# A change to a kernel

A Trainium2 kernel in Tile. Each change is traced through the code before it is run; then its result is given, and at the end why.

## The inputs

From the reference program:

~~~python
kernel_name = 'mk_prb_d1_jaxref_r2_cbaa89'
_drawn_inputs = setup_inputs
def setup_inputs(seed: int=0):
    np.random.seed(seed)
    _w = jnp.asarray
    def _L0_attn_setup():
        import jax, jax.numpy as jnp
        import numpy as np
        import math
        D_MODEL = 512
        NUM_HEADS = 16
        D_HEAD = D_MODEL // NUM_HEADS
        N_FREQ = D_HEAD // 2 + 1
        COMPRESSION_RATIO = 0.5
        def _spectral_filter(t, mask):
            tf = jnp.fft.rfft(t, axis=-1)
            tf = tf * mask
            return jnp.fft.irfft(tf, n=t.shape[-1], axis=-1).astype(t.dtype)
        key = jax.random.key(seed)
        k_x, k_qkv, k_out, k_b, k_m = jax.random.split(key, 5)
        B, S = (2, 1024)
        x = jax.random.normal(k_x, (B, S, D_MODEL), dtype=jnp.float32)
        w_qkv = jax.random.normal(k_qkv, (D_MODEL, 3 * D_MODEL), dtype=jnp.float32) / math.sqrt(D_MODEL)
        w_out = jax.random.normal(k_out, (D_MODEL, D_MODEL), dtype=jnp.float32) / math.sqrt(D_MODEL)
        b_out = jax.random.normal(k_b, (D_MODEL,), dtype=jnp.float32) * 0.01
        init_logit = math.log(COMPRESSION_RATIO / (1.0 - COMPRESSION_RATIO))
        mask_logits = init_logit + 0.1 * jax.random.normal(k_m, (N_FREQ,), dtype=jnp.float32)
        return {'x': x, 'w_qkv': w_qkv, 'w_out': w_out, 'b_out': b_out, 'mask_logits': mask_logits}
    _L0_attn_in = _L0_attn_setup()
    def _L0_ffn_setup():
        import jax, jax.numpy as jnp
        import numpy as np
        EXPERT_NUM = 8
        CAPACITY = 100
        key = jax.random.key(seed)
        k1, k2, k3 = jax.random.split(key, 3)
        B, S, H, E = (8, 1024, 512, EXPERT_NUM)
        x = jax.random.normal(k1, (B, S, H), dtype=jnp.float32)
        w_gate = jax.random.normal(k2, (H, E), dtype=jnp.float32) * 0.02
        w_expert = jax.random.normal(k3, (H, H), dtype=jnp.float32) * 0.02
        b_expert = jnp.zeros((H,), dtype=jnp.float32)
        return {'x': x, 'w_gate': w_gate, 'w_expert': w_expert, 'b_expert': b_expert}
    _L0_ffn_in = _L0_ffn_setup()
    _d = {'L0_attn_x': _L0_attn_in['x'], 'L0_attn_w_qkv': _L0_attn_in['w_qkv'], 'L0_attn_w_out': _L0_attn_in['w_out'], 'L0_attn_b_out': _L0_attn_in['b_out'], 'L0_attn_mask_logits': _L0_attn_in['mask_logits'], 'L0_ffn_w_gate': _L0_ffn_in['w_gate'], 'L0_ffn_w_expert': _L0_ffn_in['w_expert'], 'L0_ffn_b_expert': _L0_ffn_in['b_expert']}
    _x0 = _d['L0_attn_x']
    _d['L0_attn_x'] = jax.random.normal(jax.random.fold_in(jax.random.key(seed), 1), (4, 2048, 512), dtype=_x0.dtype)
    del _x0
    return _d
def setup_inputs(seed=0):
    import zlib
    import numpy as np
    out = dict(_drawn_inputs(seed))
    spreads = {'L0_ffn_b_expert': (0.0, 0.8)}
    factors = {'L0_attn_b_out': 6.026, 'L0_attn_mask_logits': 49.429, 'L0_ffn_w_gate': 6.028}
    for name, (base, spread) in spreads.items():
        noise = np.random.default_rng([zlib.crc32(name.encode()), seed]).standard_normal(out[name].shape)
        drawn = base * np.exp(spread * noise) if base else spread * noise
        out[name] = jnp.asarray(drawn.astype(out[name].dtype))
    for name, factor in factors.items():
        out[name] = (out[name] * factor).astype(out[name].dtype)
    return out
~~~

## The kernel

This version passes the check below.

~~~python
import itertools
import math
from contextlib import ExitStack
from types import SimpleNamespace
import numpy as np
import concourse.bass as bass
import concourse.tile as tile
from concourse import mybir
from concourse._compat import with_exitstack
F32 = mybir.dt.float32
BF16 = mybir.dt.bfloat16
I32 = mybir.dt.int32
AF = mybir.ActivationFunctionType
ALU = mybir.AluOpType
AX = mybir.AxisListType
PSUM = bass.MemoryType.PSUM
DRAM = bass.MemoryType.DRAM
B, S, DM = 4, 2048, 512
H, DH = 16, 32
NF = DH // 2 + 1
E, CAP = 8, 100
P = 128
NT = S // P
NR = DM // P
HG = P // DH
NG = H // HG
QB = 512
NQ = S // QB
TQ = QB // P
SLOTS = E * CAP
ST = -(-SLOTS // P)
NTAB = 4
FAR = 1 << 20
EPS = 1e-5
SCALE = 1.0 / math.sqrt(DH)
WIN = 2
NW = NT // WIN
MAX_AHEAD = 40
def shape_constants():
    d = np.arange(DH)
    angle = 2.0 * np.pi * np.outer(np.arange(NF), d) / DH
    waves = np.concatenate([np.cos(angle), np.sin(angle)])
    waves[[NF, 2 * NF - 1]] = 0.0
    weight = np.full(NF, 2.0 / DH)
    weight[[0, NF - 1]] = 1.0 / DH
    weighted = waves * np.concatenate([weight, weight])[:, None]
    freq = np.stack([np.tile(weighted, (1, P // DH)), np.tile(waves, (1, P // DH))], axis=1)
    i = np.arange(P)
    eye = np.eye(P)
    upto = i[:, None] <= i[None, :]
    same_head = i[:, None] // DH == i[None, :] // DH
    square = np.stack([eye, upto, same_head], axis=1)
    falling = np.broadcast_to(E - np.arange(E), (P, E))
    token = np.arange(NT)[None, :] * P + i[:, None]
    return {
        "c_freq": freq.astype(np.float32),
        "c_square": square.astype(np.float32),
        "c_falling": np.ascontiguousarray(falling, dtype=np.float32),
        "c_token": token.astype(np.float32),
    }
class InOrder:
    def __init__(self, tc, engine):
        self.tc, self.engine = tc, engine
    def __getattr__(self, name):
        act = getattr(self.engine, name)
        def pinned(*args, **kwargs):
            before = len(self.tc.nc.cur_bb.bb.instructions)
            done = act(*args, **kwargs)
            if "dma_start" in name:
                every = self.tc.nc.cur_bb.bb.instructions
                mine = [i for i in every[before:] if i.engine == done.ins.engine and i is not done.ins]
                last = next(i for i in reversed(every[:before]) if i.engine == done.ins.engine)
                for ins in mine:
                    self.tc.add_manual_dep(
                        ins,
                        last.name,
                        mybir.DependencyInfo(mybir.DependencyClass.NoSync, mybir.DependencyReason.DATA),
                        reason="in order",
                    )
                    last = ins
            return self.tc.keep_in_program_order(done)
        return pinned
@with_exitstack
def attention_and_top1_experts(ctx: ExitStack, tc: tile.TileContext, a: dict, out: bass.AP):
    nc = tc.nc
    x = a["L0_attn_x"].rearrange("b (g t p) d -> b g p t d", t=TQ, p=P)
    o = out.rearrange("b (g t p) d -> b g p t d", t=TQ, p=P)
    w_qkv = a["L0_attn_w_qkv"].rearrange("(r p) n -> p r n", p=P)
    const = ctx.enter_context(tc.tile_pool(name="const", bufs=1))
    rows = a["L0_attn_x"].rearrange("b s d -> (b s) d")
    out_rows = out.rearrange("b s d -> (b s) d")
    dram1 = ctx.enter_context(tc.tile_pool(name="dram1", bufs=1, space=DRAM))
    scratch = ctx.enter_context(tc.tile_pool(name="scratch", bufs=2, space=DRAM))
    psum = ctx.enter_context(tc.tile_pool(name="psum", bufs=1, space=PSUM))
    array = psum.tile([P, 8, QB], F32, name="array")
    turns = itertools.cycle(range(8))
    def bank():
        return array[:, next(turns), :]
    def joined(i, j):
        if j == i + 1:
            return [(slice(0, 2), array[:, i : i + 2, :])]
        return [(slice(0, 1), array[:, i : i + 1, :]), (slice(1, 2), array[:, j : j + 1, :])]
    freq = const.tile([2 * NF, 2, P], F32, name="freq")
    nc.scalar.dma_start(out=freq, in_=a["c_freq"])
    square = const.tile([P, 3, P], F32, name="square")
    nc.scalar.dma_start(out=square, in_=a["c_square"])
    ident, upto, same_head = (square[:, j, :] for j in range(3))
    falling = const.tile([P, E], F32, name="falling")
    nc.scalar.dma_start(out=falling, in_=a["c_falling"])
    token = const.tile([P, NT], F32, name="token")
    nc.scalar.dma_start(out=token, in_=a["c_token"])
    mask = const.tile([2 * NF, 1], F32, name="mask")
    logit_col = a["L0_attn_mask_logits"].rearrange("(f o) -> f o", o=1)
    nc.scalar.dma_start(out=mask[0:NF], in_=logit_col)
    nc.scalar.dma_start(out=mask[NF : 2 * NF], in_=logit_col)
    ones = const.tile([P, P], F32, name="ones")
    nc.gpsimd.memset(ones, 1.0)
    ones_b = const.tile([P, P], BF16, name="ones_b")
    nc.gpsimd.memset(ones_b, 1.0)
    eps = const.tile([P, 1], F32, name="eps")
    nc.gpsimd.memset(eps, EPS)
    carry = const.tile([P, E], F32, name="carry")
    nc.gpsimd.memset(carry, 0.0)
    seq = ctx.enter_context(tc.tile_pool(name="seq", bufs=1))
    qkv = ctx.enter_context(tc.tile_pool(name="qkv", bufs=2))
    weights = ctx.enter_context(tc.tile_pool(name="weights", bufs=2))
    chunks = ctx.enter_context(tc.tile_pool(name="chunks", bufs=2))
    probs_pool = ctx.enter_context(tc.tile_pool(name="probs", bufs=2))
    work = ctx.enter_context(tc.tile_pool(name="work", bufs=2))
    small = ctx.enter_context(tc.tile_pool(name="small", bufs=1))
    def chunk(name):
        tag, bufs = ("y", 1) if name == "y" else ("xs", None)
        return chunks.tile([P, TQ, DM], F32, tag=tag, name=name, bufs=bufs)
    def probs(odd):
        name = "odd" if odd else "even"
        return probs_pool.tile([P, 2, 2, QB], F32, tag=name, name=name, bufs=2 if odd else 3)
    wd = [dram1.tile([P, NR, 3, P], F32, name=f"wd{c}") for c in range(NG)]
    raw = {}
    for s in range(2):
        for g in range(NR // 2):
            if g == 0:
                both = probs(s == 1)
            raw[s, g] = both[:, g]
            nc.scalar.dma_start(out=raw[s, g], in_=w_qkv[:, 2 * g : 2 * g + 2, s * DM : (s + 1) * DM])
    for c in range(NG):
        cols = slice(2 * DM + c * P, 2 * DM + (c + 1) * P)
        nc.scalar.dma_start(out=wd[c][:, :, 2, :], in_=w_qkv[:, :, cols])
    nc.scalar.activation(mask, mask, AF.Sigmoid)
    masked = work.tile([P, DM], F32, tag="num", name="masked")[0 : 2 * NF, 0:P]
    nc.vector.tensor_scalar(masked, freq[:, 0, :], mask[:, 0:1], None, ALU.mult)
    pf = bank()[:, 0:P]
    nc.tensor.matmul(pf, lhsT=masked, rhs=freq[:, 1, :], start=True, stop=True)
    filt = work.tile([P, DM], F32, tag="den", name="filt", bufs=1)[:, 0:P]
    nc.vector.tensor_tensor(filt, pf, same_head, ALU.mult)
    on = SimpleNamespace(tensor=nc.tensor, vector=nc.vector, scalar=nc.scalar, gpsimd=nc.gpsimd)
    def filter_weights(c):
        for s in range(2):
            pt, pw = bank(), bank()
            for r in range(NR):
                on.tensor.transpose(
                    pt[:, r * P : (r + 1) * P], raw[s, r // 2][:, r % 2, c * P : (c + 1) * P], ident
                )
            if s == 0:
                both = probs(c == 1)
            wt = both[:, s]
            on.scalar.copy(wt[:, 0, :], pt)
            for r in range(NR):
                at = slice(r * P, (r + 1) * P)
                on.tensor.matmul(pw[:, at], lhsT=wt[:, 0, at], rhs=filt, start=True, stop=True)
            on.scalar.copy(wt[:, 1, :], pw)
            nc.sync.dma_start(out=wd[c][:, :, s, :], in_=wt[:, 1, :].rearrange("p (r n) -> p r n", r=NR))
    xnT = seq.tile([P, NR, S], F32, name="xnT")
    def token_stage(b):
        stats = small.tile([P, NT, 6], F32, name="stats")
        mv = small.tile([P, NT, 2], F32, name="mv")
        rstd = small.tile([P, NT], F32, name="rstd")
        shift = small.tile([P, NT], F32, name="shift")
        held = {}
        def load(n, name="xs"):
            held[n] = chunk(name)
            nc.sync.dma_start(out=held[n], in_=x[b, n])
        def measure(i):
            on.vector.bn_stats(stats[:, i, :], held[i // TQ][:, i % TQ, :])
            on.vector.bn_aggr(mv[:, i, :], stats[:, i, :])
        def bias(i):
            row = held[i // TQ][:, i % TQ, :]
            on.gpsimd.tensor_tensor(row, row, b_out, ALU.add)
        def first_sums(n):
            nc.sync.dma_start(out=o[b, n], in_=held[n])
        def scale(first=0, last=NT):
            at = slice(first, last)
            on.scalar.activation(rstd[:, at], mv[:, at, 1], AF.Sqrt, bias=eps[:, 0:1])
            on.vector.reciprocal(rstd[:, at], rstd[:, at])
            on.gpsimd.tensor_tensor(shift[:, at], mv[:, at, 0], rstd[:, at], ALU.mult)
            on.gpsimd.tensor_scalar(shift[:, at], shift[:, at], -1.0, None, ALU.mult)
        def normalize(i):
            xn = held[i // TQ][:, i % TQ, :]
            on.scalar.activation(xn, xn, AF.Identity, bias=shift[:, i : i + 1], scale=rstd[:, i : i + 1])
        def turn(i):
            for j in (i, i + 1):
                px = bank()
                xn = held[j // TQ][:, j % TQ, :]
                for r in range(NR):
                    on.tensor.transpose(px[:, r * P : (r + 1) * P], xn[:, r * P : (r + 1) * P], ident)
                on.scalar.copy(xnT[:, :, j * P : (j + 1) * P], px.rearrange("p (r n) -> p r n", r=NR))
        logits = small.tile([P, NT, E], F32, name="logits")
        def score(n):
            if n > 0:
                pg = bank()
                for t in range(TQ):
                    on.tensor.transpose(
                        pg[:, t * E : (t + 1) * E], held["byx"][0:E, t * P : (t + 1) * P], ident[0:E, 0:E]
                    )
                on.vector.tensor_copy(
                    logits[:, (n - 1) * TQ : n * TQ, :], pg[:, 0 : TQ * E].rearrange("p (t e) -> p t e", e=E)
                )
            if n < NQ:
                pg = bank()
                for r in range(NR):
                    on.tensor.matmul(
                        pg[0:E, :],
                        lhsT=w_gate[:, r, :],
                        rhs=xnT[:, r, n * QB : (n + 1) * QB],
                        start=(r == 0),
                        stop=(r == NR - 1),
                    )
                held["byx"] = work.tile([P, QB], F32, tag="byx", name="byx", bufs=1)
                on.scalar.copy(held["byx"][0:E, :], pg[0:E, :])
        full = [P, NT, E]
        probs = small.tile(full, F32, name="probs")
        gate = small.tile([P, NT], F32, name="gate")
        first = small.tile([P, NT], F32, name="first")
        top = small.tile([P, NT], F32, name="top")
        total = small.tile([P, NT], F32, name="total")
        slot = small.tile([P, NT], I32, name="slot")
        entry = small.tile([P, NT, 2], F32, name="entry")
        chosen = small.tile(full, F32, name="chosen")
        placed = small.tile(full, F32, name="placed")
        count = small.tile([P, NT], F32, name="count")
        over = small.tile([P, NT], F32, name="over")
        def wide(row):
            return row.unsqueeze(2).to_broadcast(full)
        def below_top():
            on.vector.reduce_max(top, logits, axis=AX.X)
            on.gpsimd.tensor_tensor(probs, logits, wide(top), ALU.subtract)
            on.scalar.activation(probs, probs, AF.Exp)
        def divide():
            on.vector.reduce_sum(total, probs, axis=AX.X)
            on.vector.reciprocal(total, total)
            on.gpsimd.tensor_tensor(probs, probs, wide(total), ALU.mult)
        def best():
            on.vector.reduce_max(gate, probs, axis=AX.X)
            on.vector.tensor_tensor(chosen, probs, wide(gate), ALU.is_equal)
        def ranked():
            on.gpsimd.tensor_tensor(chosen, chosen, falling.unsqueeze(1).to_broadcast(full), ALU.mult)
        def first_best():
            on.vector.reduce_max(first, chosen, axis=AX.X)
            on.vector.tensor_tensor(chosen, chosen, wide(first), ALU.is_equal)
        def place():
            pp = bank()[:, 0 : NT * E]
            on.tensor.matmul(pp, lhsT=upto, rhs=chosen.rearrange("p i e -> p (i e)"), start=True, stop=False)
            before = carry.unsqueeze(1).to_broadcast(full)
            on.tensor.matmul(pp.rearrange("p (i e) -> p i e", e=E), lhsT=ones, rhs=before, start=False, stop=False)
            for i in range(NT - 1):
                later = NT - 1 - i
                on.tensor.matmul(
                    pp[:, (i + 1) * E :].rearrange("p (i e) -> p i e", e=E),
                    lhsT=ones,
                    rhs=chosen[:, i : i + 1, :].to_broadcast([P, later, E]),
                    start=False,
                    stop=(later == 1),
                )
            on.vector.tensor_tensor(placed, pp.rearrange("p (i e) -> p i e", e=E), chosen, ALU.mult)
        def carry_on():
            here = small.tile([P, E], F32, name="here")
            on.vector.reduce_sum(here, chosen.rearrange("p i e -> p e i"), axis=AX.X)
            on.gpsimd.tensor_tensor(carry, carry, here, ALU.add)
        def locate():
            on.vector.reduce_sum(count, placed, axis=AX.X)
            on.gpsimd.tensor_scalar(over, count, float(CAP), float(FAR), ALU.is_gt, ALU.mult)
            on.gpsimd.tensor_tensor(count, count, over, ALU.add)
        def note():
            on.gpsimd.tensor_scalar(over, first, -float(CAP), float(SLOTS - 1), ALU.mult, ALU.add)
            on.gpsimd.tensor_tensor(count, count, over, ALU.add)
            on.gpsimd.tensor_copy(slot, count)
            on.gpsimd.tensor_scalar(entry[:, :, 0], token, float(b * S), None, ALU.add)
            on.gpsimd.tensor_copy(entry[:, :, 1], gate)
        def enter(i):
            on.gpsimd.indirect_dma_start(
                tables[i % NTAB],
                bass.IndirectOffsetOnAxis(ap=slot[:, i : i + 1], axis=0),
                entry[:, i, :],
                None,
                bounds_check=SLOTS - 1,
                oob_is_err=False,
            )
        route = [lambda n=n: score(n) for n in range(NQ + 1)]
        route += [below_top, divide, best, ranked, first_best, place, carry_on, locate, note]
        route += [lambda i=i: enter(i) for i in range(NT)]
        return load, measure, scale, normalize, turn, route, bias, first_sums
    qs, ks, vs = {}, {}, {}
    wg, wo = {}, {}
    def load_qkv_weights(k):
        wg[k] = weights.tile([P, NR, 3, P], F32, name="wg")
        nc.sync.dma_start(out=wg[k], in_=wd[k % NG])
    def load_out_weights(k):
        c = k % NG
        wo[k] = weights.tile([P, DM], F32, name="wo")
        nc.sync.dma_start(out=wo[k], in_=a["L0_attn_w_out"][c * P : (c + 1) * P, :])
    def columns(out, lhsT, rhs, **flags):
        for h in range(HG):
            at = slice(DH * h, DH * (h + 1))
            on.tensor.matmul(out[at], lhsT=lhsT[:, at], rhs=rhs, **flags)
    def query_key(k, n, s):
        cols = slice(n * QB, (n + 1) * QB)
        pq = bank()
        for r in range(NR):
            columns(pq, wg[k][:, r, s, :], xnT[:, r, cols], start=(r == 0), stop=(r == NR - 1))
        if s == 0:
            qs[k, n] = qkv.tile([P, QB], F32, tag="q", name="q", bufs=5)
            on.scalar.copy(qs[k, n], pq)
        else:
            if n == 0:
                ks[k] = qkv.tile([P, S], F32, tag="k", name="k")
            on.scalar.copy(ks[k][:, cols], pq)
    def value(k, n):
        if n == 0:
            vs[k] = qkv.tile([P, NT, P], F32, tag="v", name="v")
        pv = bank()
        for t in range(TQ):
            i = n * TQ + t
            tok = slice(t * P, (t + 1) * P)
            for r in range(NR):
                columns(
                    pv[:, tok],
                    xnT[:, r, i * P : (i + 1) * P],
                    wg[k][:, r, 2, :],
                    start=(r == 0),
                    stop=(r == NR - 1),
                )
        on.scalar.copy(vs[k][:, n * TQ : (n + 1) * TQ, :], pv.rearrange("p (t d) -> p t d", t=TQ))
    def projections(k):
        order = [(query_key, 0, 1), (query_key, 0, 0)]
        order += [(query_key, n, 1) for n in range(1, NQ)] + [(query_key, 1, 0)]
        order += [(value, n) for n in range(NQ)] + [(query_key, n, 0) for n in range(2, NQ)]
        return [lambda f=f, at=at: f(k, *at) for f, *at in order]
    stream = [
        (k, n, m, t, u)
        for k in range(B * NG)
        for n in range(NQ)
        for m in range(NQ)
        for t in range(TQ)
        for u in (1, 0)
    ]
    parts, negms = {}, {}
    full_blocks = []
    def max_matmuls(item, half):
        k, n, m, t, u = item
        for h in range(2):
            at = DH * (2 * u + h)
            on.tensor.matmul(
                array[:, half[h], :],
                lhsT=qs[k, n][at : at + DH, t * P : (t + 1) * P],
                rhs=ks[k][at : at + DH, m * QB : (m + 1) * QB],
                start=True,
                stop=True,
            )
    def max_reduce(item, half):
        k, n, m, t, u = item
        if (k, n) not in parts:
            parts[k, n] = small.tile([P, HG, TQ, NQ], F32, name="part", bufs=2)
        for heads, scored in joined(*half):
            part = parts[k, n][:, 2 * u : 2 * u + 2, t, m]
            on.vector.reduce_max(part[:, heads], scored, axis=AX.X)
        if (m, t, u) == (NQ - 1, TQ - 1, 0):
            full_blocks.append((k, n))
    negs = {}
    def max_negate(k, n):
        negs[k, n] = small.tile([P, HG * TQ], F32, name="neg")
        part = parts.pop((k, n)).rearrange("p h t m -> p (h t) m")
        on.vector.tensor_reduce(negs[k, n], part, AX.X, ALU.max, negate=True)
    def max_close(k, n):
        pn = bank()[0 : HG * TQ, 0:P]
        on.tensor.matmul(pn, lhsT=negs.pop((k, n)), rhs=ident, start=True, stop=True)
        rest = small.tile([HG * TQ, P], F32, name="rest")
        row = small.tile([HG * TQ, 3, P], BF16, name="row", bufs=2)
        on.scalar.copy(rest, pn)
        on.gpsimd.tensor_copy(row[:, 0, :], rest)
        for i in (1, 2):
            on.gpsimd.tensor_tensor(rest, rest, row[:, i - 1, :], ALU.subtract)
            on.gpsimd.tensor_copy(row[:, i, :], rest)
        negms[k, n] = qkv.tile([P, QB], BF16, tag="negm", name="negm", bufs=3)
        for i in range(3):
            nc.sync.dma_start(out=negms[k, n][i::DH, :], in_=row[:, i, :])
    taken = {}
    def expert_steps():
        def begin():
            w_exp = chunk("w_exp")
            nc.sync.dma_start(out=w_exp, in_=a["L0_ffn_w_expert"].rearrange("(r p) n -> p r n", p=P))
            b_exp = work.tile([P, DM], F32, tag="b_exp", name="b_exp", bufs=1)
            nc.sync.dma_start(out=b_exp, in_=a["L0_ffn_b_expert"].partition_broadcast(P))
            entries = small.tile([P, NTAB, ST, 2], F32, name="entries")
            for i, table in enumerate(tables):
                nc.sync.dma_start(out=entries[:, i], in_=table.rearrange("(t p) c -> p t c", p=P))
            entry = small.tile([P, ST, 2], F32, name="entry1")
            for i, op in enumerate((ALU.min, ALU.max)):
                on.vector.tensor_reduce(
                    entry[:, :, i], entries[:, :, :, i].rearrange("p n t -> p t n"), AX.X, op
                )
            who = small.tile([P, ST], I32, name="who")
            on.vector.tensor_copy(who, entry[:, :, 0])
            xg = [chunk("xg"), small.tile([P, ST - TQ, DM], F32, name="xg1")]
            for half in xg:
                on.gpsimd.memset(half, 0.0)
            mv = small.tile([P, ST, 2], F32, name="mv1")
            index = [bass.IndirectOffsetOnAxis(ap=who[:, i : i + 1], axis=0) for i in range(ST)]
            bound = {"bounds_check": B * S - 1, "oob_is_err": False}
            taken.update(mv=mv, w_exp=w_exp, b_exp=b_exp, entry=entry, index=index, bound=bound, xg=xg)
        def row(i):
            return taken["xg"][i // TQ][:, i % TQ, :]
        def fetch(i):
            on.gpsimd.indirect_dma_start(row(i), None, rows, taken["index"][i], **taken["bound"])
        def measure(i):
            stats = small.tile([P, 6], F32, name="stats1")
            on.vector.bn_stats(stats, row(i))
            on.vector.bn_aggr(taken["mv"][:, i, :], stats)
        def scale():
            rstd = small.tile([P, ST], F32, name="rstd1")
            on.scalar.activation(rstd, taken["mv"][:, :, 1], AF.Sqrt, bias=eps[:, 0:1])
            on.vector.reciprocal(rstd, rstd)
            shift = small.tile([P, ST], F32, name="shift1")
            on.gpsimd.tensor_tensor(shift, taken["mv"][:, :, 0], rstd, ALU.mult)
            on.gpsimd.tensor_scalar(shift, shift, -1.0, None, ALU.mult)
            taken.update(rstd=rstd, shift=shift)
        def expert(i):
            if i >= 2:
                at = slice(i - 2, i - 1)
                pe = bank()
                for r in range(NR):
                    on.tensor.matmul(
                        pe,
                        lhsT=taken["xt"][:, r * P : (r + 1) * P],
                        rhs=taken["w_exp"][:, r, :],
                        start=(r == 0),
                        stop=(r == NR - 1),
                    )
                on.vector.tensor_tensor(row(i - 2), pe, taken["b_exp"], ALU.add)
            if 1 <= i <= ST:
                px = bank()
                for r in range(NR):
                    on.tensor.transpose(px[:, r * P : (r + 1) * P], row(i - 1)[:, r * P : (r + 1) * P], ident)
                taken["xt"] = work.tile([P, QB], F32, tag="byx", name="xt", bufs=1)
                on.scalar.copy(taken["xt"], px)
            if i >= 2:
                on.scalar.activation(row(i - 2), row(i - 2), AF.Copy, scale=taken["entry"][:, at, 1])
            if i < ST:
                at = slice(i, i + 1)
                on.scalar.activation(
                    row(i), row(i), AF.Identity, bias=taken["shift"][:, at], scale=taken["rstd"][:, at]
                )
        return begin, fetch, measure, scale, expert
    def gather_row(i):
        taken["sum"] = work.tile([P, DM], F32, tag="byx", name="yg", bufs=1)
        on.gpsimd.indirect_dma_start(taken["sum"], None, out_rows, taken["index"][i], **taken["bound"])
    def add_row(i):
        row = taken["xg"][i // TQ][:, i % TQ, :]
        on.gpsimd.tensor_tensor(row, row, taken["sum"], ALU.add)
    def scatter_row(i):
        row = taken["xg"][i // TQ][:, i % TQ, :]
        on.gpsimd.indirect_dma_start(out_rows, taken["index"][i], row, None, **taken["bound"])
    def scores(k, n, j, u, half):
        for h in range(2):
            at = DH * (2 * u + h)
            on.tensor.matmul(
                half[h],
                lhsT=ks[k][at : at + DH, j * P : (j + 1) * P],
                rhs=qs[k, n][at : at + DH, :],
                start=False,
                stop=True,
            )
    def shift(k, n, u, half):
        for h in range(2):
            at = DH * (2 * u + h)
            on.tensor.matmul(
                half[h],
                lhsT=ones_b[at : at + 3, :],
                rhs=negms[k, n][at : at + 3, :],
                start=True,
                stop=False,
            )
    def four_heads(out, weights, pr, **flags):
        for h in range(HG):
            at = slice(DH * h, DH * (h + 1))
            on.tensor.matmul(out[at], lhsT=weights(at), rhs=pr[:, h // 2, h % 2, :], **flags)
    def products(k, n, j, tile, num):
        po = bank()
        four_heads(po, lambda at: vs[k][:, j, at], tile, start=True, stop=True)
        if j == 0:
            on.scalar.copy(num, po)
        else:
            on.vector.tensor_tensor(num, num, po, ALU.add)
    def row_sums(tiles):
        pf = bank()
        for tile in tiles:
            four_heads(pf, lambda at: ones[:, 0:DH], tile, start=tile is tiles[0], stop=tile is tiles[-1])
        return pf
    def project(k, ot, t):
        pj = bank()
        columns(pj, ot[:, t * P : (t + 1) * P], wo[k], start=True, stop=True)
        return pj
    def close_steps(k, n, num, acc):
        b = k // NG
        held = {}
        def fold():
            den = work.tile([P, QB], F32, tag="den", name="den", bufs=1)
            on.scalar.copy(den, row_sums([acc]))
            held["sums"] = scratch.tile([HG, QB], F32, name="sums")
            nc.sync.dma_start(out=held["sums"], in_=den[0::DH, :])
        def fetch():
            held["few"] = small.tile([P, HG * QB // P], F32, name="few", bufs=2)
            nc.sync.dma_start(out=held["few"], in_=held["sums"].rearrange("h (c e) -> (h c) e", e=HG * QB // P))
        def invert():
            on.vector.reciprocal(held["few"], held["few"])
            held["inverse"] = scratch.tile([HG, QB], F32, name="inverse")
            nc.sync.dma_start(
                out=held["inverse"].rearrange("h (c e) -> (h c) e", e=HG * QB // P), in_=held["few"]
            )
        def spread():
            held["factor"] = work.tile([P, QB], F32, tag="factor", name="factor", bufs=1)
            for h in range(HG):
                nc.sync.dma_start(
                    out=held["factor"][DH * h : DH * (h + 1)], in_=held["inverse"][h].partition_broadcast(DH)
                )
        def divide():
            held["ot"] = work.tile([P, QB], F32, tag="ot", name="ot")
            on.gpsimd.tensor_tensor(held["ot"], num, held["factor"], ALU.mult)
        def result(t):
            if t == 0:
                held["y"] = chunk("y")
            on.scalar.copy(held["y"][:, t, :], project(k, held["ot"], t))
        def add():
            on.gpsimd.dma_start(out=o[b, n], in_=held["y"], accum_op=ALU.add)
        steps = [(2, fold), (3, fetch), (4, invert), (5, spread), (6, divide)]
        return steps + [(7, result, 0), (7, result, 1), (8, result, 2), (8, result, 3), (9, add)]
    def close_last(k, n, num, tiles, y):
        b = k // NG
        pf = row_sums(tiles)
        ot = work.tile([P, QB], F32, tag="ot", name="ot")
        den = work.tile([P, QB], F32, tag="den", name="den", bufs=1)
        for t in range(TQ):
            cols = slice(t * P, (t + 1) * P)
            on.vector.reciprocal(den[:, cols], pf[:, cols])
            on.gpsimd.tensor_tensor(ot[:, cols], num[:, cols], den[:, cols], ALU.mult)
        for t in range(TQ):
            on.vector.tensor_tensor(y[:, t, :], y[:, t, :], project(k, ot, t), ALU.add)
            if t % 2 == 1:
                nc.sync.dma_start(out=o[b, n, :, t - 1 : t + 1, :], in_=y[:, t - 1 : t + 1, :])
    load, measure, scale, normalize, turn, first_route, first_bias, first_sums = token_stage(0)
    for n in range(NQ):
        tiles = range(n * TQ, (n + 1) * TQ)
        load(n, "y" if n == 2 else "xs")
        for i in tiles:
            measure(i)
        scale(tiles[0], tiles[-1] + 1)
        for i in tiles:
            normalize(i)
            if i % 2 == 1:
                turn(i - 1)
        if n == 0:
            filter_weights(0)
            load_qkv_weights(0)
    w_gate = const.tile([P, NR, E], F32, name="w_gate")
    nc.scalar.dma_start(out=w_gate, in_=a["L0_ffn_w_gate"].rearrange("(r p) e -> p r e", p=P))
    b_out = const.tile([P, DM], F32, name="b_out")
    nc.scalar.dma_start(out=b_out, in_=a["L0_attn_b_out"].partition_broadcast(P))
    tables = [dram1.tile([ST * P, 2], F32, name=f"table{i}") for i in range(NTAB)]
    nobody = const.tile([P, ST, 2], F32, name="nobody")
    nc.gpsimd.memset(nobody, 0.0)
    nc.gpsimd.memset(nobody[:, :, 0], float(FAR))
    for table in tables:
        nc.sync.dma_start(out=table.rearrange("(t p) c -> p t c", p=P), in_=nobody)
    load_out_weights(0)
    first_projections = projections(0)
    for step in first_projections[:2]:
        step()
    ahead, first_projections = first_projections[2:7], first_projections[7:]
    on.tensor, on.vector, on.scalar, on.gpsimd = (
        InOrder(tc, engine) for engine in (nc.tensor, nc.vector, nc.scalar, nc.gpsimd)
    )
    closing = {}
    for i, item in enumerate(stream[:MAX_AHEAD]):
        if i % 4 == 0 and ahead:
            ahead.pop(0)()
        if i % 10 == 9 and i < 30:
            filter_weights(i // 10 + 1)
        if i == 30:
            early = small.tile([P, 1], F32, name="early")
            on.scalar.activation(early, eps, AF.Exp)
        half = next(turns), next(turns)
        max_matmuls(item, half)
        max_reduce(item, half)
        while full_blocks:
            closing[i + 2] = full_blocks.pop(0)
            max_negate(*closing[i + 2])
        if i in closing:
            max_close(*closing[i])
    load_qkv_weights(1)
    GW = NQ * NW
    agenda = [[] for _ in range(B * NG * GW + 2 * NW)]
    def at(window, step, *args):
        agenda[window].append(lambda: step(*args))
    stage = {}
    def begin_stage(b):
        stage["all"] = token_stage(b)
    def in_stage(which, *args):
        stage["all"][which](*args)
    def follow_route(i):
        stage["all"][5][i]()
    def place_experts(start):
        begin, fetch, measure, scale, expert = expert_steps()
        first = start + 18
        at(first, begin)
        for i in range(ST):
            at(first + 1 + i, fetch, i)
            at(first + 3 + i, measure, i)
        at(first + 11, scale)
        for i in range(ST + 2):
            at(first + 12 + i, expert, i)
        for i in range(ST):
            free = start + GW + i * NW + 10
            for step in (gather_row, add_row, scatter_row):
                at(free, step, i)
                free += 1
    def plan(k):
        b, c = divmod(k, NG)
        start = k * GW
        if k == 0:
            for i, step in enumerate(first_projections):
                at(i, step)
            for i, step in enumerate(first_route):
                at(NW + i, step)
            for n in range(NQ):
                at(1 + 4 * n, load, n)
                for i in range(TQ):
                    at(3 + 4 * n + i // 2, first_bias, n * TQ + i)
                at(5 + 4 * n, first_sums, n)
        if k == (B - 1) * NG:
            place_experts(start)
        if k + 1 == B * NG:
            return
        at(start + GW // 2, load_out_weights, k + 1)
        if k + 2 < B * NG:
            at(start + GW // 2, load_qkv_weights, k + 2)
        first, last = len(first_projections) if k == 0 else 0, GW - 1
        if c == NG - 2 and b + 1 < B:
            at(start + 10, begin_stage, b + 1)
            for n in range(NQ):
                at(start + 11 + 4 * n, in_stage, 0, n)
                at(start + 18 + 4 * n, in_stage, 7, n)
            for i in range(NT):
                at(start + 13 + i, in_stage, 1, i)
                at(start + 14 + i, in_stage, 6, i)
            at(start + GW - 2, in_stage, 2)
            at(start + GW - 2, in_stage, 0, 0)
            at(start + GW - 1, in_stage, 0, 1)
        elif c == NG - 1:
            for n in (2, 3):
                at(start + 2 * n - 1, in_stage, 0, n)
            for i in range(NT):
                at(start + i // 2 + i // 8, in_stage, 3, i)
                if i % 2 == 1:
                    at(start + i // 2 + i // 8 + 1, in_stage, 4, i - 1)
            for i in range(len(first_route)):
                at(start + 10 + i, follow_route, i)
            first, last = 10, GW
        steps = projections(k + 1)
        for i, step in enumerate(steps):
            at(start + first + (last - first) * i // len(steps), step)
    def pair(first, second):
        on.gpsimd.dma_start(out=first, in_=second, accum_op=ALU.add)
    def add_to(acc, tile):
        for u in range(2):
            on.gpsimd.tensor_tensor(acc[:, u], acc[:, u], tile[:, u], ALU.add)
    pairs, adds = {}, {}
    left = None
    window = 0
    maxima = stream[MAX_AHEAD:]
    for k in range(B * NG):
        plan(k)
        for n in range(NQ):
            num = work.tile([P, QB], F32, tag="num", name="num")
            acc = probs_pool.tile([P, 2, 2, QB], F32, tag="acc", name="acc")
            tiles = {0: acc}
            for w in range(NW):
                even, odd = w * WIN, w * WIN + 1
                if window in pairs:
                    pair(*pairs.pop(window))
                if window in adds:
                    add_to(*adds.pop(window))
                here = agenda[window]
                cut = (len(here) + 1) // 2
                for j in (even, odd):
                    if j > 0:
                        tiles[j] = probs(j == odd)
                    for u in range(2):
                        half = bank(), bank()
                        mate = maxima.pop(0) if maxima else None
                        shift(k, n, u, half)
                        if mate:
                            mh = next(turns), next(turns)
                            max_matmuls(mate, mh)
                        scores(k, n, j, u, half)
                        for h in range(2):
                            on.scalar.activation(tiles[j][:, u, h, :], half[h], AF.Exp, scale=SCALE)
                        if mate:
                            max_reduce(mate, mh)
                    while full_blocks:
                        block = full_blocks.pop(0)
                        max_negate(*block)
                        at(window + 1, max_close, *block)
                    if left:
                        products(*left)
                    left = k, n, j, tiles[j], num
                    for step in here[:cut] if j == even else here[cut:]:
                        step()
                last = (k, n) == (B * NG - 1, NQ - 1)
                if not last or w < NW - 1:
                    pairs[window + 1] = tiles[even], tiles[odd]
                    if 0 < w and not (last and w == NW - 2):
                        adds[window + 2] = acc, tiles[even]
                if last and w == NW - 2:
                    y = chunk("xs")
                    nc.sync.dma_start(out=y, in_=o[B - 1, n])
                window += 1
            if not last:
                for after, *step in close_steps(k, n, num, acc):
                    at(window + after, *step)
    products(*left)
    for step in agenda[window]:
        step()
    close_last(k, n, num, [acc, *(tiles[j] for j in (NT - 4, NT - 2, NT - 1))], y)
    for steps in agenda[window + 1 :]:
        for step in steps:
            step()
_INS = [
    "L0_attn_x",
    "L0_attn_w_qkv",
    "L0_attn_w_out",
    "L0_attn_b_out",
    "L0_attn_mask_logits",
    "L0_ffn_w_gate",
    "L0_ffn_w_expert",
    "L0_ffn_b_expert",
]
def kernel(**inputs):
    import concourse.bacc as bacc
    from concourse.bass_utils import run_bass_kernel_spmd
    nc = bacc.Bacc("TRN2", target_bir_lowering=False, num_devices=1)
    host = {n: np.ascontiguousarray(inputs[n]) for n in _INS}
    host.update(shape_constants())
    arrays, args = {}, {}
    for name, value in host.items():
        arrays[f"in_{name}_dram"] = value
        args[name] = nc.dram_tensor(
            f"in_{name}_dram", value.shape, mybir.dt.from_np(value.dtype), kind="ExternalInput"
        ).ap()
    out = nc.dram_tensor("out_0_dram", (B, S, DM), F32, kind="ExternalOutput").ap()
    with tile.TileContext(nc) as tc:
        attention_and_top1_experts(tc, args, out)
    r = run_bass_kernel_spmd(nc, [arrays], core_ids=[0])
    return r.results[0]["out_0_dram"]
~~~

## The check

Each version is built for the chip and then run in the instruction-level simulator with its race detector on. The run must end, and the outputs must be finite and agree with the reference within bounds. A version can fail by a data race, a semaphore race, a deadlock, NaN or inf, wrong values, a read of memory that it has not written, or a refusal by the build. The simulator fills memory that was never written with NaN and refuses most reads of bytes that still belong to an earlier tile. Tile gives a tile its slot at its first write; tiles of one tag take their slots in the order in which the code first writes them, while other ready work may be reordered; a deadlock over slots is found when the kernel is built.

## Change 1, to the kernel above

~~~diff
--- before.py
+++ after.py
@@ -125,7 +125,7 @@
     qkv = ctx.enter_context(tc.tile_pool(name="qkv", bufs=2))
     weights = ctx.enter_context(tc.tile_pool(name="weights", bufs=2))
     chunks = ctx.enter_context(tc.tile_pool(name="chunks", bufs=2))
-    probs_pool = ctx.enter_context(tc.tile_pool(name="probs", bufs=2))
+    probs_pool = ctx.enter_context(tc.tile_pool(name="probs", bufs=3))
     work = ctx.enter_context(tc.tile_pool(name="work", bufs=2))
     small = ctx.enter_context(tc.tile_pool(name="small", bufs=1))
     def chunk(name):
@@ -133,7 +133,7 @@
         return chunks.tile([P, TQ, DM], F32, tag=tag, name=name, bufs=bufs)
     def probs(odd):
         name = "odd" if odd else "even"
-        return probs_pool.tile([P, 2, 2, QB], F32, tag=name, name=name, bufs=2 if odd else 3)
+        return probs_pool.tile([P, 2, 2, QB], F32, tag=name, name=name, bufs=3 if odd else 5)
     wd = [dram1.tile([P, NR, 3, P], F32, name=f"wd{c}") for c in range(NG)]
     raw = {}
     for s in range(2):
@@ -240,6 +240,10 @@
         over = small.tile([P, NT], F32, name="over")
         def wide(row):
             return row.unsqueeze(2).to_broadcast(full)
+        def in_array(of):
+            copy = bank()[:, 0 : NT * E].rearrange("p (i e) -> p i e", e=E)
+            on.scalar.copy(copy, of)
+            return copy
         def below_top():
             on.vector.reduce_max(top, logits, axis=AX.X)
             on.gpsimd.tensor_tensor(probs, logits, wide(top), ALU.subtract)
@@ -250,12 +254,12 @@
             on.gpsimd.tensor_tensor(probs, probs, wide(total), ALU.mult)
         def best():
             on.vector.reduce_max(gate, probs, axis=AX.X)
-            on.vector.tensor_tensor(chosen, probs, wide(gate), ALU.is_equal)
+            on.vector.tensor_tensor(chosen, in_array(probs), wide(gate), ALU.is_equal)
         def ranked():
             on.gpsimd.tensor_tensor(chosen, chosen, falling.unsqueeze(1).to_broadcast(full), ALU.mult)
         def first_best():
             on.vector.reduce_max(first, chosen, axis=AX.X)
-            on.vector.tensor_tensor(chosen, chosen, wide(first), ALU.is_equal)
+            on.vector.tensor_tensor(chosen, in_array(chosen), wide(first), ALU.is_equal)
         def place():
             pp = bank()[:, 0 : NT * E]
             on.tensor.matmul(pp, lhsT=upto, rhs=chosen.rearrange("p i e -> p (i e)"), start=True, stop=False)
@@ -301,7 +305,7 @@
     qs, ks, vs = {}, {}, {}
     wg, wo = {}, {}
     def load_qkv_weights(k):
-        wg[k] = weights.tile([P, NR, 3, P], F32, name="wg")
+        wg[k] = weights.tile([P, NR, 3, P], F32, name="wg", bufs=1)
         nc.sync.dma_start(out=wg[k], in_=wd[k % NG])
     def load_out_weights(k):
         c = k % NG
@@ -532,7 +536,7 @@
                     out=held["factor"][DH * h : DH * (h + 1)], in_=held["inverse"][h].partition_broadcast(DH)
                 )
         def divide():
-            held["ot"] = work.tile([P, QB], F32, tag="ot", name="ot")
+            held["ot"] = work.tile([P, QB], F32, tag="ot", name="ot", bufs=1)
             on.gpsimd.tensor_tensor(held["ot"], num, held["factor"], ALU.mult)
         def result(t):
             if t == 0:
@@ -540,12 +544,12 @@
             on.scalar.copy(held["y"][:, t, :], project(k, held["ot"], t))
         def add():
             on.gpsimd.dma_start(out=o[b, n], in_=held["y"], accum_op=ALU.add)
-        steps = [(2, fold), (3, fetch), (4, invert), (5, spread), (6, divide)]
-        return steps + [(7, result, 0), (7, result, 1), (8, result, 2), (8, result, 3), (9, add)]
+        steps = [(2, fold), (3, fetch), (4, invert), (5, spread), (7, divide)]
+        return steps + [(8, result, 0), (8, result, 1), (9, result, 2), (9, result, 3), (10, add)]
     def close_last(k, n, num, tiles, y):
         b = k // NG
         pf = row_sums(tiles)
-        ot = work.tile([P, QB], F32, tag="ot", name="ot")
+        ot = work.tile([P, QB], F32, tag="ot", name="ot", bufs=1)
         den = work.tile([P, QB], F32, tag="den", name="den", bufs=1)
         for t in range(TQ):
             cols = slice(t * P, (t + 1) * P)
@@ -604,7 +608,6 @@
             max_negate(*closing[i + 2])
         if i in closing:
             max_close(*closing[i])
-    load_qkv_weights(1)
     GW = NQ * NW
     agenda = [[] for _ in range(B * NG * GW + 2 * NW)]
     def at(window, step, *args):
@@ -627,7 +630,7 @@
         for i in range(ST + 2):
             at(first + 12 + i, expert, i)
         for i in range(ST):
-            free = start + GW + i * NW + 10
+            free = start + GW + i * NW + 11
             for step in (gather_row, add_row, scatter_row):
                 at(free, step, i)
                 free += 1
@@ -650,8 +653,10 @@
             return
         at(start + GW // 2, load_out_weights, k + 1)
         if k + 2 < B * NG:
-            at(start + GW // 2, load_qkv_weights, k + 2)
-        first, last = len(first_projections) if k == 0 else 0, GW - 1
+            at(start + GW - 1, load_qkv_weights, k + 2)
+        if k == 0:
+            at(len(first_projections), load_qkv_weights, 1)
+        first, last = len(first_projections) + 2 if k == 0 else 0, GW - 1
         if c == NG - 2 and b + 1 < B:
             at(start + 10, begin_stage, b + 1)
             for n in range(NQ):
@@ -672,15 +677,15 @@
                     at(start + i // 2 + i // 8 + 1, in_stage, 4, i - 1)
             for i in range(len(first_route)):
                 at(start + 10 + i, follow_route, i)
-            first, last = 10, GW
+            first, last = 10, GW - 1
         steps = projections(k + 1)
         for i, step in enumerate(steps):
             at(start + first + (last - first) * i // len(steps), step)
     def pair(first, second):
         on.gpsimd.dma_start(out=first, in_=second, accum_op=ALU.add)
-    def add_to(acc, tile):
+    def add_to(tile, sum_before):
         for u in range(2):
-            on.gpsimd.tensor_tensor(acc[:, u], acc[:, u], tile[:, u], ALU.add)
+            on.gpsimd.tensor_tensor(tile[:, u], tile[:, u], sum_before[:, u], ALU.add)
     pairs, adds = {}, {}
     left = None
     window = 0
@@ -689,8 +694,7 @@
         plan(k)
         for n in range(NQ):
             num = work.tile([P, QB], F32, tag="num", name="num")
-            acc = probs_pool.tile([P, 2, 2, QB], F32, tag="acc", name="acc")
-            tiles = {0: acc}
+            tiles = {}
             for w in range(NW):
                 even, odd = w * WIN, w * WIN + 1
                 if window in pairs:
@@ -700,8 +704,7 @@
                 here = agenda[window]
                 cut = (len(here) + 1) // 2
                 for j in (even, odd):
-                    if j > 0:
-                        tiles[j] = probs(j == odd)
+                    tiles[j] = probs(j == odd)
                     for u in range(2):
                         half = bank(), bank()
                         mate = maxima.pop(0) if maxima else None
@@ -727,18 +730,18 @@
                 if not last or w < NW - 1:
                     pairs[window + 1] = tiles[even], tiles[odd]
                     if 0 < w and not (last and w == NW - 2):
-                        adds[window + 2] = acc, tiles[even]
+                        adds[window + 2] = tiles[even], tiles[even - WIN]
                 if last and w == NW - 2:
                     y = chunk("xs")
                     nc.sync.dma_start(out=y, in_=o[B - 1, n])
                 window += 1
             if not last:
-                for after, *step in close_steps(k, n, num, acc):
+                for after, *step in close_steps(k, n, num, tiles[NT - WIN]):
                     at(window + after, *step)
     products(*left)
     for step in agenda[window]:
         step()
-    close_last(k, n, num, [acc, *(tiles[j] for j in (NT - 4, NT - 2, NT - 1))], y)
+    close_last(k, n, num, [tiles[j] for j in (NT - 6, NT - 4, NT - 2, NT - 1)], y)
     for steps in agenda[window + 1 :]:
         for step in steps:
             step()
~~~

### Trace

1. The diff in order.
   - `probs_pool` default goes 2 to 3; tags `even` 3 to 5 and `odd` 2 to 3. Tag `acc` disappears.
   - `in_array` adds a ScalarE copy into a PSUM bank for `best` and `first_best`.
   - `wg` goes to one slot; its loads move (wg[1] to window 5, others to `start + GW - 1`).
   - `ot` goes to one slot in `divide` and in `close_last`.
   - `close_steps`: divide 6 to 7, results 7/8 to 8/9, add 9 to 10.
   - Scatter windows shift by one, and projection windows become `first` 7 for k = 0 and `last` GW - 1 for c = 3.
   - `add_to` becomes a running sum through the even tiles; `close_steps` gets `tiles[NT - WIN]`, `close_last` gets tiles 10, 12, 14, 15.

2. Space. A probs tile holds 2*2*512*4 = 8192 bytes per partition. Before: 3 + 2 + 2 = 7 tiles, 57344 bytes. After: 5 + 3 = 8 tiles, 65536 bytes, so +8192. `wg` is 4*3*128*4 = 6144 bytes, one slot fewer; `ot` is 2048 bytes, one slot fewer. The net change is 0, so space is unaffected.

3. `in_array`. The copy writes `array[:, bank, 0:128]` as F32, 512 bytes in one bank, from SBUF. The Trainium skill's PSUM page allows ScalarE writes of 4-byte dtypes, and a VectorE instruction with at most one PSUM tensor input. In `best`, the inputs are PSUM `copy` and SBUF `wide(gate)`; the output is SBUF. Could the extra `bank()` break a pair of banks? After it a pair may be (7, 0), and `joined` splits that into two reductions. Tile orders the accesses to `array`. Closed by `if j == i + 1` and its fallback.

4. Even-tag slots. In the preamble raw[0], filter 0, 2 and 3 take even slots, four of five. In the loop, window W's even tile is paired at W+1, summed at W+2, and read as `sum_before` at W+3. Its slot is reused by W+5. For the last window of a block, w = 7, with the block starting at w0: add at w0+9, fold at 2 + (w0+8) = w0+10, which is W+3 again. At W+5 all readers have been issued. The odd tile is read by the pair at W+1 and by the late product at W+1; reuse comes at W+3. Clear.

5. Sum values. For w = 1, tile 2 gains tile 0, already paired at w0+1; w = 7 yields the whole sum in tile 14. In the final block adds are made for w = 1..5, so tile 10 holds tiles 0 through 11. Tile 12 is paired (w = 6, at window 511), and 14 and 15 are raw. `NT - 6, NT - 4, NT - 2, NT - 1` names exactly those, each counted once.

6. `wg` with one slot. `projections(0)` has 12 steps: 2 immediate, 5 in `ahead` (popped at i = 0, 4, 8, 12, 16), 5 in windows 0..4. The wg[1] load is at window 5, so all readers of wg[0] were issued. Projections(1): 7 + 24*i//12, windows 7, 9, ... 29. wg[2] loads at 31. A middle k: 31*11//12 = 28, load at 31. c = 3: 10 + 21*11//12 = 29, load at 31. Every load follows the last reader in program order and precedes the next projection by a window.

7. Are projections early enough for the maxima? Forty items are done ahead, four per window, so item 128 of k = 1 falls in window 22. ks[1] column 0 is at 7, qs[1,0] at 9, columns 1..3 at 11, 13, 15; needed at 22, 24, 26, 28. qs[1,1] at 17 is needed at 30. Query slots: qs[1,1] reuses qs[0,0], last read in window 7; qs[1,3] at 29 reuses qs[0,2], last read in window 23. For c = 3, Q1 at 18 and the last K at 17 are also in time.

8. Now `ot` with one slot. For an ordinary block ending at window counter V: divide at V+7, results at V+8 (t = 0, 1) and V+9 (t = 2, 3). The next divide is V+15. Readers are issued before the next write, so ordinary turnover works.

9. The end is different. There are 16*4*8 = 512 windows. Block (15, 2) occupies 496..503, so V = 504. Its divide is at 511, results 0 and 1 at 512, results 2 and 3 at 513, add at 514. After the loop `window` is 512. The code runs `for step in agenda[window]:`, which is 512 only, then `close_last(...)`, and only then `for steps in agenda[window + 1 :]`, which has 513.

10. Question: can `close_last` obtain its `ot`? It makes `ot = work.tile(..., tag="ot", name="ot", bufs=1)` and first writes it with `on.gpsimd.tensor_tensor(ot[:, cols], ...)`. The only slot belongs to block (15, 2)'s tile. That tile is released after all its readers, which include `project(k, held["ot"], 2)` and `project(k, held["ot"], 3)` from window 513.

11. Could those TensorE reads go ahead of the last block's work? `columns` calls `on.tensor.matmul`, and `on.tensor` is `InOrder`, ending in `keep_in_program_order(done)`. In the code, `close_last`'s four `project(k, ot, t)` calls come first on TensorE, and they read the new `ot`. So:
   - the new `ot` write on GpSimd waits for the old tile's release;
   - the release waits for results 2 and 3 on TensorE;
   - those stand behind `close_last`'s projections;
   - those need the new `ot`.

   The cycle is closed. Before the change the results fell at 511 and 512, ahead of `close_last`, and there were two slots; now both protections are gone.

12. Remaining places. The scatter offset `+ 11` follows the later add: with start 384 its last step is 384 + 32 + 48 + 13 = 477, within the agenda. `add` at 514 is within 528 entries. `chunk("y")` has one slot and `close_last` uses tag `xs`, so no second cycle arises there.

13. Weighing. Space, sums, PSUM operands and `wg` all hold. The single `ot` slot is requested in `close_last` while two pinned readers of the old tile are still to come on TensorE. This does not depend on timing, and a slot deadlock is found when the kernel is built. The forecast is a deadlock over the `ot` slot.

Verdict before the run: it deadlocks (chance of passing: 3 in 100).

### Result

The version deadlocked.

~~~text
DeadlockException: Deadlock detected!
Tile ot_38214 (needed by I-38217, InstTensorTensor from kernel.py::68) is waiting for a slot of tag 'ot' (without tag= or offset=, a tile's tag is its name) of pool 'work' (bufs=1); all of that tag's slots are held by ot_38162.
If the tiles on a line above must be live at the same time, raise bufs= for their tag or give some of them another tag.
  line 771, in kernel: with tile.TileContext(nc) as tc:
~~~

## Trying a fix

Steps 9 to 11 found this fault: `ot_38214` is `close_last`'s tile, needed by tensor_tensor I-38217, and `ot_38162` is block (15, 2)'s, holding the only `ot` slot. The last tile needs a slot released earlier; `factor`, last read by the divide in window 511, supplies one.

~~~diff
--- before.py
+++ after.py
@@ -550,5 +550,5 @@
         b = k // NG
         pf = row_sums(tiles)
-        ot = work.tile([P, QB], F32, tag="ot", name="ot", bufs=1)
+        ot = work.tile([P, QB], F32, tag="factor", name="ot", bufs=1)
         den = work.tile([P, QB], F32, tag="den", name="den", bufs=1)
         for t in range(TQ):
~~~

The last `factor` is read only by the divide in window 511, which precedes `close_last` on GpSimd, so its slot frees without the results of window 513. Both tags hold [P, QB] F32 with one slot, so space stays level. The add in window 514 meets no second `y` request, and the even, odd, `num` and `wg` turnovers hold. The main risk is a fault in the longer sums that this deadlock hid. Chance of passing: 88 in 100.

The patched version passed the check.

The run confirms that the deadlock is gone and that the sums, `wg` loads and scatter windows pass together; it tests none of them alone, and the patched version was not run on a chip. The patch cures the fault. It gives up no part of the change: the earlier `factor` tile's reader already precedes `close_last`'s multiplies on GpSimd. Running window 513 before `close_last` is another place to mend.

## Why change 1 failed

Two rules decide it: Tile frees a slot only after every use of the tile that holds it, and `InOrder` keeps each engine's pinned instructions in program order. Before the change, tag `ot` had two slots, and results 2 and 3 of block (15, 2) came before `close_last`, so either would have kept the last tile's request from waiting on later reads.

On a chip. The build stops while the instructions are being ordered, so no program exists and nothing reaches a chip.

The trace in hindsight. Steps 9 to 11 decided it, and they hold. The space sum in step 2, +8192 − 6144 − 2048 = 0 bytes, and the `wg` windows and query slots in steps 6 and 7 recount as stated. The patched version keeps the rest of change 1 and passes, so in simulation `in_array`, the running sum, the single `wg` slot and the scatter offsets hold together, though no run tested one of them alone.

To carry over. When a tag is cut to one slot and its steps are delayed, check every next request for that tag, the drain after the main loop included: no use of the old tile may stand, in its engine's pinned order, behind an instruction that waits for the tag's next tile.
